# A change to a kernel

A Trainium2 kernel in Tile for eight cores. Each change is traced through the code before it is run; then its result is given, and at the end why.

## The inputs

From the reference program:

~~~python
kernel_name = 'mk_perceiver_d1_seqx_r4_af3934'
~~~

The reference program's inputs, by name, type and shape, before any split over the cores:

~~~text
x: bfloat16 [1, 128, 256]
ctx_1024: bfloat16 [1, 12544, 256]
L0_xattn_Wqkv: bfloat16 [768, 256]
L0_xattn_Wout: bfloat16 [256, 256]
L0_xattn_b_out: bfloat16 [256]
L0_xattn_Wgate: bfloat16 [256, 256]
L0_xattn_b_gate: bfloat16 [256]
L0_xattn_gamma: bfloat16 [256]
L0_xattn_beta: bfloat16 [256]
L0_attn_wq: bfloat16 [256, 256]
L0_attn_wk: bfloat16 [256, 256]
L0_attn_wv: bfloat16 [256, 256]
L0_attn_wo: bfloat16 [256, 256]
L0_attn_gq: bfloat16 [256]
L0_attn_gk: bfloat16 [256]
L0_attn_gv: bfloat16 [256]
L0_attn_go: bfloat16 [256]
L0_ffn_w1: bfloat16 [1024, 256]
L0_ffn_b1: bfloat16 [1024]
L0_ffn_w2: bfloat16 [256, 1024]
L0_ffn_b2: bfloat16 [256]
~~~

## The kernel

This version passes the check below. Lines that stand in the diff are not repeated here, as marked.

~~~python
import math
import numpy as np
import ml_dtypes
import concourse.bass as bass
import concourse.tile as tile
from concourse import mybir
BF = mybir.dt.bfloat16
F16 = mybir.dt.float16
F32 = mybir.dt.float32
A = mybir.AluOpType
F = mybir.ActivationFunctionType
AX = mybir.AxisListType
G8 = [list(range(8))]
NK = 1568
# ... lines 15 to 62 stand in the diff
    V, S, P, PE = nc.vector, nc.scalar, nc.gpsimd, nc.tensor
    pid = nc.sync.partition_id()
    with (
        tc.sbuf_pool(name="cst", bufs=1) as cp,
        tc.sbuf_pool(name="wrk", bufs=2) as wp,
        tc.psum_pool(name="ps", bufs=1) as pp,
    ):
        ctr = [0]
        def ct(shape, dt, name):
            return cp.tile(shape, dt, name=name)
        def bank():
            ctr[0] += 1
            return pp.tile([128, 512], F32, name=f"bk{ctr[0]}", tag="bk", bufs=3)
        def spair():
# ... lines 77 to 137 stand in the diff
        P.memset(ones1[:], 1.0)
        onesf = ct([128, 128], F32, "onesf")
        P.memset(onesf[:], 1.0)
        def rsqrt(out, in_, n):
            P.tensor_tensor(out=out, in0=in_, in1=nhalf[:, :n][:in_.shape[0]], op=A.pow)
# ... lines 143 to 206 stand in the diff
        s127 = ct([128, 4], F32, "s127")
        w1T = ct([128, 2, 8, 128], BF, "w1T")
        w2T = ct([128, 8, 256], BF, "w2T")
        def prep_out():
            pt = bank()[:].bitcast(BF)
            for c2 in range(2):
                for o2 in range(2):
                    transp(pt[:, c2 * 256 + o2 * 128:][:, :128], wout[:, o2, c2 * 128:(c2 + 1) * 128])
                    transp(pt[:, 512 + c2 * 256 + o2 * 128:][:, :128], wgate[:, o2, c2 * 128:(c2 + 1) * 128])
            V.tensor_scalar(woT[:, :, 0:256], pt[:, 0:512].rearrange("p (a b) -> p a b", a=2), 0.5, None, op0=A.mult)
            wgT = ct([128, 2, 256], BF, "wgT")
            V.tensor_copy(wgT[:].rearrange("p a b -> p (a b)"), pt[:, 512:1024])
            pg = bank()
            for c2 in range(2):
                for o2 in range(2):
                    PE.matmul(pg[:, c2 * 256:(c2 + 1) * 256], lhsT=wout[:, o2, c2 * 128:(c2 + 1) * 128], rhs=wgT[:, o2], start=(o2 == 0), stop=(o2 == 1))
            V.tensor_copy(woT[:, :, 256:512], pg[:].rearrange("p (a b) -> p a b", a=2))
            pb = bank()
            for o2 in range(2):
                PE.matmul(pb[0:1, 0:256], lhsT=boutc[:, o2:o2 + 1], rhs=wgT[:, o2], start=(o2 == 0), stop=(o2 == 1))
            V.tensor_scalar(brow[:, 0:256], bout[:], 0.5, None, op0=A.mult)
            V.tensor_tensor(out=brow[:, 256:512], in0=pb[0:1, 0:256], in1=bgate[:], op=A.add)
        invs = ct([128, 4], F32, "invs")
        def prep_scale():
            asum = ct([128, 4], F32, "asum")
            V.tensor_reduce(asum[:], w4[:].rearrange("p m t c -> p m (t c)"), axis=AX.X, op=A.add, apply_absolute_value=True)
            pb = bank()
            PE.matmul(pb[:, 0:4], lhsT=onesf[:], rhs=asum[:], start=True, stop=True)
            sw = ct([128, 4], F32, "sw")
            V.tensor_scalar(sw[:], pb[:, 0:4], 1.0 / 65536.0, 1e-5, op0=A.mult, op1=A.max)
            V.reciprocal(invs[:], sw[:])
            V.tensor_scalar(s127[:], sw[:], 1.0 / 127.0, None, op0=A.mult)
            V.tensor_scalar(s127[:, 0:1], s127[:, 0:1], 0.25, None, op0=A.mult)
        def prep_tern(m):
            t1 = wp.tile([128, 512], F16, name="tq1")
            P.tensor_scalar(t1[:], w4[:, m].rearrange("p t c -> p (t c)"), invs[:, m:m + 1], MAGIC, op0=A.mult, op1=A.add)
            t2 = wp.tile([128, 512], F16, name="tq2")
            V.tensor_scalar(t2[:], t1[:], MAGIC + 1.0, MAGIC - 1.0, op0=A.min, op1=A.max)
            t3 = wp.tile([128, 512], BF, name="tq3")
            V.tensor_scalar(t3[:], t2[:], MAGIC, None, op0=A.subtract)
            pt = bank()[:].bitcast(BF)
            for c2 in range(2):
                for o2 in range(2):
                    transp(pt[:, c2 * 256 + o2 * 128:][:, :128], t3[:, o2 * 256 + c2 * 128:][:, :128])
            V.tensor_copy(w4T[:, m].rearrange("p a b -> p (a b)"), pt[:, 0:512])
        al1 = ct([128, 8], F32, "al1")
        al2 = ct([128, 2], F32, "al2")
        bw1 = ct([128, 8, 256], BF, "bw1")
        bw2 = ct([128, 2, 1024], BF, "bw2")
        def prep_f1(hf):
            sl = slice(4 * hf, 4 * hf + 4)
            V.tensor_reduce(al1[:, sl], w1[:, sl], axis=AX.X, op=A.add, apply_absolute_value=True)
            S.activation(bw1[:, sl], w1[:, sl], F.Sign)
            V.tensor_scalar(al1[:, sl], al1[:, sl], 1.0 / 256.0, None, op0=A.mult)
            for t in range(4 * hf, 4 * hf + 4):
                V.tensor_scalar(bw1[:, t], bw1[:, t], al1[:, t:t + 1], None, op0=A.mult)
            for c2 in range(2):
                pt = bank()[:].bitcast(BF)
                for t in range(4):
                    transp(pt[:, t * 128:(t + 1) * 128], bw1[:, 4 * hf + t, c2 * 128:(c2 + 1) * 128])
                V.tensor_copy(w1T[:, c2, sl].rearrange("p a b -> p (a b)"), pt[:, 0:512])
        def prep_f2(d2):
            V.tensor_reduce(al2[:, d2:d2 + 1], w2[:, d2], axis=AX.X, op=A.add, apply_absolute_value=True)
            S.activation(bw2[:, d2], w2[:, d2], F.Sign)
            V.tensor_scalar(bw2[:, d2], bw2[:, d2], al2[:, d2:d2 + 1], 1.0 / 1024.0, op0=A.mult, op1=A.mult)
            pt = bank()[:].bitcast(BF)
# ... lines 273 to 365 stand in the diff
        with tc.collective(replica_groups=G8, shared_outs=[every[:]], sems=1) as cc:
            (recv,) = cc.sems
            inc = cc.remote_dma_broadcast_einops(every[:], mine[:], remote_sem=recv, repeat="R p f -> S p R f")
# ... lines 369 to 375 stand in the diff
        att = ct([128, 16, 16], BF, "att")
        V.tensor_tensor(out=att[:], in0=oh[:, :, 0:16], in1=rl[:].unsqueeze(2).broadcast_to([128, 16, 16]), op=A.mult)
        attf = att[:].rearrange("p h d -> p (h d)")
        pt = bank()[:].bitcast(BF)
        for c2 in range(2):
            transp(pt[:, c2 * 128:(c2 + 1) * 128], attf[:, c2 * 128:(c2 + 1) * 128])
        attT = ct([128, 2, 128], BF, "attT")
        V.tensor_copy(attT[:].rearrange("p a b -> p (a b)"), pt[:, 0:256])
        po = bank()
        PE.matmul(po[:], lhsT=ones1[:], rhs=brow[:], start=True, stop=False)
        for c2 in range(2):
            PE.matmul(po[:], lhsT=attT[:, c2], rhs=woT[:, c2], start=False, stop=(c2 == 1))
        th = ct([128, 256], F32, "th")
        S.activation(th[:], po[:, 256:512], F.Tanh, scale=0.5)
        dd = ct([128, 256], F32, "dd")
        V.tensor_tensor(out=dd[:], in0=po[:, 0:256], in1=resh[:], op=A.subtract)
        uu = ct([128, 256], F32, "uu")
        V.tensor_tensor(out=uu[:], in0=po[:, 0:256], in1=xres[:], op=A.add)
        x1 = ct([128, 256], F32, "x1")
        V.tensor_tensor(out=dd[:], in0=dd[:], in1=th[:], op=A.mult)
        V.tensor_tensor(out=x1[:], in0=dd[:], in1=uu[:], op=A.add)
        mv1 = ct([128, 2], F32, "mv1")
        stats(mv1[:], x1[:])
        v1 = ct([128, 1], F32, "v1")
        V.tensor_scalar(v1[:], mv1[:, 1:2], 1.0 + 1e-6, 1e-11, op0=A.mult, op1=A.add)
        r1 = ct([128, 1], F32, "r1")
        rsqrt(r1[:], v1[:], 1)
        def quant(xg, am, s, s127w, n, name):
            t = ct([128, n], F32, name + "t")
            V.tensor_scalar(t[:], am, s, 1e-5, op0=A.mult, op1=A.max)
            rc = ct([128, n], F32, name + "rc")
            V.reciprocal(rc[:], t[:])
            ef = ct([128, n], F32, name + "ef")
            V.tensor_scalar(ef[:], rc[:], s, 127.0, op0=A.mult, op1=A.mult)
            iv = ct([128, n], F32, name + "iv")
            V.tensor_tensor(out=iv[:], in0=t[:], in1=s127w, op=A.mult)
            y16 = ct([128, n, 256], F16, name + "y16")
            yq = ct([128, n, 256], BF, name + "yq")
            for m in range(n):
                V.tensor_scalar(y16[:, m], xg[:, m], ef[:, m:m + 1], MAGIC, op0=A.mult, op1=A.add)
                V.tensor_scalar(yq[:, m], y16[:, m], MAGIC, iv[:, m:m + 1], op0=A.subtract, op1=A.mult)
            return yq
        xg = ct([128, 3, 256], F32, "xg")
        am = ct([128, 3], F32, "am")
        for m in range(3):
            V.scalar_tensor_tensor(xg[:, m], in0=x1[:], scalar=mv1[:, 0:1], in1=gqkvo[:, m], op0=A.subtract, op1=A.mult)
            V.tensor_reduce(am[:, m:m + 1], xg[:, m], axis=AX.X, op=A.max, apply_absolute_value=True)
        yq = quant(xg, am[:], r1[:], s127[:, 0:3], 3, "q3")
        pt = bank()[:].bitcast(BF)
        for m in range(3):
            for c2 in range(2):
                transp(pt[:, (m * 2 + c2) * 128:][:, :128], yq[:, m, c2 * 128:(c2 + 1) * 128])
        yT = ct([128, 3, 2, 128], BF, "yT")
        for m in range(3):
            (V.tensor_copy if m != 1 else S.copy)(yT[:, m].rearrange("p a b -> p (a b)"), pt[:, m * 256:(m + 1) * 256])
        pq, pk, pv = bank(), bank(), bank()
        for o2 in range(2):
            for c2 in range(2):
                PE.matmul(pq[:, o2 * 128:(o2 + 1) * 128], lhsT=w4T[:, 0, c2, o2 * 128:(o2 + 1) * 128], rhs=yT[:, 0, c2], start=(c2 == 0), stop=(c2 == 1))
                PE.matmul(pk[:, o2 * 128:(o2 + 1) * 128], lhsT=w4T[:, 1, c2, o2 * 128:(o2 + 1) * 128], rhs=yT[:, 1, c2], start=(c2 == 0), stop=(c2 == 1))
        for c2 in range(2):
            PE.matmul(pv[:, 0:256], lhsT=yT[:, 2, c2], rhs=w4T[:, 2, c2], start=(c2 == 0), stop=(c2 == 1))
        qTm = ct([128, 2, 2, 128], BF, "qTm")
        kTs = ct([128, 2, 128], BF, "kTs")
        V.tensor_scalar(qTm[:, :, 0], pq[:, 0:256].rearrange("p (j q) -> p j q", j=2), pm[:, 0:1], None, op0=A.mult)
        S.activation(qTm[:, :, 1], pq[:, 0:256].rearrange("p (j q) -> p j q", j=2), F.Copy, scale=pm[:, 1:2])
        S.copy(kTs[:].rearrange("p j q -> p (j q)"), pk[:, 0:256])
        V2 = ct([128, 16, 17], BF, "V2")
        P.memset(V2[:, :, 16:17], 1.0)
        V.tensor_copy(V2[:, :, 0:16], pv[:, 0:256].rearrange("p (h d) -> p h d", d=16))
        O2 = pp.tile([128, 272], F32, name="O2", tag="O", bufs=1)
        first = True
# ... lines 448 to 454 stand in the diff
                    PE.matmul(sp[:, b, j * 256:(j + 1) * 256], lhsT=kTs[r0:r0 + 32, j], rhs=qTm[r0:r0 + 32, j].rearrange("p e q -> p (e q)"), start=False, stop=(j == 1))
            pb = wp.tile([128, 2, 512], BF, name="pb", bufs=4)
            S.activation(pb[:], sp[:], F.Exp)
            for b in range(2):
                for j in range(2):
                    for e in range(2):
                        h = 8 * j + 2 * (2 * ch + b) + e
                        PE.matmul(O2[:, h * 17:h * 17 + 17], lhsT=pb[:, b, (2 * j + e) * 128:][:, :128], rhs=V2[:, h], start=first, stop=(ch + b + j + e == 4))
                        first = False
        o2h = O2[:].rearrange("p (h d) -> p h d", d=17)
        rl2 = ct([128, 16], F32, "rl2")
        V.reciprocal(rl2[:], o2h[:, :, 16])
        yy = ct([128, 16, 16], F32, "yy")
        V.tensor_tensor(out=yy[:], in0=o2h[:, :, 0:16], in1=rl2[:].unsqueeze(2).broadcast_to([128, 16, 16]), op=A.mult)
        yyf = yy[:].rearrange("p h d -> p (h d)")
        ysq = ct([128, 256], F32, "ysq")
        ssq = ct([128, 1], F32, "ssq")
        S.activation(ysq[:], yyf, F.Square, accum_out=ssq[:])
        v2 = ct([128, 1], F32, "v2")
        V.tensor_scalar(v2[:], ssq[:], 1.0 / 256.0, 1e-6, op0=A.mult, op1=A.add)
        r2 = ct([128, 1], F32, "r2")
        rsqrt(r2[:], v2[:], 1)
        yg = ct([128, 1, 256], F32, "yg")
        am2 = ct([128, 1], F32, "am2")
        V.tensor_tensor(out=yg[:, 0], in0=yyf, in1=gqkvo[:, 3], op=A.mult)
        V.tensor_reduce(am2[:], yg[:, 0], axis=AX.X, op=A.max, apply_absolute_value=True)
        yo = quant(yg, am2[:], r2[:], s127[:, 3:4], 1, "q1")
        pt = bank()[:].bitcast(BF)
        for c2 in range(2):
            transp(pt[:, c2 * 128:(c2 + 1) * 128], yo[:, 0, c2 * 128:(c2 + 1) * 128])
        yoT = ct([128, 2, 128], BF, "yoT")
        V.tensor_copy(yoT[:].rearrange("p a b -> p (a b)"), pt[:, 0:256])
        pw = bank()
        for c2 in range(2):
            PE.matmul(pw[:, 0:256], lhsT=yoT[:, c2], rhs=w4T[:, 3, c2], start=(c2 == 0), stop=(c2 == 1))
        x2 = ct([128, 256], F32, "x2")
        V.tensor_tensor(out=x2[:], in0=pw[:, 0:256], in1=x1[:], op=A.add)
        mv2 = ct([128, 2], F32, "mv2")
        stats(mv2[:], x2[:])
        v3 = ct([128, 1], F32, "v3")
        V.tensor_scalar(v3[:], mv2[:, 1:2], 1e-5, None, op0=A.add)
        r3 = ct([128, 1], F32, "r3")
        rsqrt(r3[:], v3[:], 1)
        xf = ct([128, 256], BF, "xf")
        V.tensor_scalar(xf[:], x2[:], mv2[:, 0:1], r3[:], op0=A.subtract, op1=A.mult)
        pt = bank()[:].bitcast(BF)
        for c2 in range(2):
            transp(pt[:, c2 * 128:(c2 + 1) * 128], xf[:, c2 * 128:(c2 + 1) * 128])
        xfT = ct([128, 2, 128], BF, "xfT")
        V.tensor_copy(xfT[:].rearrange("p a b -> p (a b)"), pt[:, 0:256])
        hp = spair()
        hT = ct([128, 8, 128], BF, "hT")
        for b in range(2):
            PE.matmul(hp[:, b], lhsT=b1[:], rhs=sel[:, b * 512:(b + 1) * 512], start=True, stop=False)
            for t in range(4):
                for c2 in range(2):
                    PE.matmul(hp[:, b, t * 128:(t + 1) * 128], lhsT=w1T[:, c2, 4 * b + t], rhs=xfT[:, c2], start=False, stop=(t == 3 and c2 == 1))
            S.activation(hT[:, 4 * b:4 * b + 4].rearrange("p a b -> p (a b)"), hp[:, b], F.Gelu)
        pf = bank()
        PE.matmul(pf[:, 0:256], lhsT=ones1[:], rhs=b2[:], start=True, stop=False)
        for t in range(8):
            PE.matmul(pf[:, 0:256], lhsT=hT[:, t], rhs=w2T[:, t], start=False, stop=(t == 7))
        ob = ct([128, 256], BF, "ob")
        V.tensor_tensor(out=ob[:], in0=pf[:, 0:256], in1=x2[:], op=A.add)
        nc.sync.dma_start(out=outs[0][0], in_=ob[:])
~~~

## The check

Each version is built for the chip and then run in the instruction-level simulator with its race detector on. The run must end, and the outputs must be finite and agree with the reference within bounds. A version can fail by a data race, a semaphore race, a deadlock, NaN or inf, wrong values, a read of memory that it has not written, or a refusal by the build. The simulator fills memory that was never written with NaN and refuses most reads of bytes that still belong to an earlier tile. Tile gives a tile its slot at its first write; tiles of one tag take their slots in the order in which the code first writes them, while other ready work may be reordered; a deadlock over slots is found when the kernel is built.

## Change 1, to the kernel above

~~~diff
--- before.py
+++ after.py
@@ -15,48 +15,57 @@
 NT = 12
 MAGIC = 1536.0
 def input_shard_spec():
-    return {"ctx_1024": (None, ("core_a", "core_b", "hbm"), None)}
+    return {}
 def _tables():
+    b = ml_dtypes.bfloat16
     inv = 1.0 / 10000.0 ** (np.arange(0, 16, 2) / 16.0)
-    loc = np.concatenate([(np.arange(128)[None, :] * NT + np.arange(NT)[:, None]).reshape(-1), np.arange(NT * 128, NK)])
-    rope = np.zeros((8, 128, NK), np.float32)
+    p = np.arange(128)
+    loc = np.stack([(t // 6) * 768 + p * 6 + t % 6 for t in range(NT)], 1)
+    loct = np.arange(NT * 128, NK)
+    def cs(k):
+        ang = k[..., None] * inv
+        c, s = np.cos(ang), np.sin(ang)
+        return np.concatenate([s, s, c, c], -1)
+    def hat(k, nb):
+        pos = (k + 0.5) / 98.0 - 0.5
+        j0 = np.floor(pos)
+        n0 = (j0 + 1).astype(int) - nb
+        h = np.zeros(k.shape + (16,))
+        np.put_along_axis(h, n0[..., None], (1.0 - (pos - j0))[..., None], -1)
+        np.put_along_axis(h, n0[..., None] + 1, (pos - j0)[..., None], -1)
+        return h
+    pf = p.astype(np.float32)
+    d = np.abs(pf[None, :] - pf[:, None])
+    b128 = np.exp(-d * 0.1) - d * 0.05
+    core = np.zeros((8, 128, 448))
     for c in range(8):
-        ang = (NK * c + loc)[None, :] * inv[:, None]
-        cs, sn = np.cos(ang), np.sin(ang)
-        rope[c] = np.tile(np.concatenate([cs, cs, sn, sn]), (4, 1))
-    pos = (loc + 0.5) / 98.0 - 0.5
-    j0 = np.floor(pos)
-    fr = pos - j0
-    n0 = (j0 + 1).astype(int)
-    wt = np.zeros((32, NK), np.float32)
-    wt[n0, np.arange(NK)] = 1.0 - fr
-    wt[n0 + 1, np.arange(NK)] = fr
-    wt = np.tile(wt, (4, 1))
-    p = np.arange(128, dtype=np.float32)
-    d = np.abs(p[None, :] - p[:, None])
-    b128 = np.exp(-d * 0.1) - d * 0.05
-    bias = np.zeros((8, 32, 512), np.float32)
-    for c in range(8):
-        idx = np.clip(16 * c - 1 + np.arange(18), 0, 127)
-        bias[c, :18] = np.tile(b128[idx], (1, 4))
-    bias = np.tile(bias[:, None], (1, 4, 1, 1)).reshape(8 * 128, 512)
-    angq = np.arange(128)[:, None] * inv[None, :]
+        core[c, :, 0:384] = cs(NK * c + loc).reshape(128, 384)
+        core[c, 0:32, 384:416] = cs(NK * c + loct)
+        for g in range(2):
+            idx = np.clip(16 * c - 1 + 8 * g + np.arange(16), 0, 127)
+            core[c, :, 416 + 16 * g:432 + 16 * g] = b128[idx].T
+    cst = np.zeros((128, C_END), np.uint16)
+    def put(o, v):
+        v = np.ascontiguousarray(v).view(np.uint16)
+        cst[:v.shape[0], o:o + v.shape[1]] = v
+    put(C_IDB, np.eye(128).astype(b))
+    put(C_IDH, np.eye(128).astype(np.float16))
+    angq = p[:, None] * inv[None, :]
     cq, sq = np.cos(angq) * 0.25, np.sin(angq) * 0.25
-    ropeq = np.concatenate([cq, cq, -sq, sq], 1).astype(np.float32)
-    k = np.arange(128)
-    cm = np.where(k[:, None] > k[None, :], -30000.0, 0.0).astype(np.float32)
-    cm = np.tile(cm, (1, 4))
+    put(C_RQ, np.concatenate([cq, cq, -sq, sq], 1).astype(np.float32))
+    h12 = np.stack([hat(loc[:, t], 8 * (t // 6)) for t in range(NT)], 1)
+    put(C_HAT, h12.reshape(128, 192).astype(np.float16))
+    put(C_HTT, hat(loct, 8).astype(np.float16))
     pm = np.zeros((128, 2), np.float32)
-    pm[(k // 16) % 2 == 0, 0] = 1.0
-    pm[(k // 16) % 2 == 1, 1] = 1.0
+    pm[(p // 16) % 2 == 0, 0] = 1.0
+    pm[(p // 16) % 2 == 1, 1] = 1.0
+    put(C_PM, pm)
+    put(C_CM, np.where(p[:, None] > p[None, :], -30000.0, 0.0).astype(b))
     sel = np.zeros((8, 8, 128), np.float32)
     for i in range(8):
         sel[i, i] = 1.0
-    b = ml_dtypes.bfloat16
-    return dict(
-        rope=rope.reshape(1024, NK).astype(np.float16), wt=wt.astype(np.float16),
-        bias=bias.astype(np.float16), ropeq=ropeq, cm=cm.astype(b),
-        ident=np.eye(128, dtype=np.float32).astype(b), pm=pm, sel=sel.reshape(8, 1024).astype(b))
+    return dict(core=core.reshape(1024, 448).astype(np.float16), cst=cst.view(np.float16), sel=sel.reshape(8, 1024).astype(b))
+C_IDB, C_IDH, C_RQ, C_HAT, C_HTT, C_PM, C_CM, C_END = 0, 128, 256, 320, 512, 528, 532, 660
 def kernel(tc, ins, outs):
     nc = tc.nc
     T = {k: nc.inline_tensor(v, name="tab_" + k) for k, v in _tables().items()}
@@ -77,61 +86,63 @@
             ctr[0] += 1
             return pp.tile([128, 2, 512], F32, name=f"sp{ctr[0]}", tag="sp", bufs=2)
         ctx = ins["ctx_1024"][0]
+        x_sb = ct([128, 256], BF, "x_sb")
+        cst = ct([128, C_END], F16, "cst")
+        wqkv = ct([128, 6, 256], BF, "wqkv")
         cx = ct([128, NT, 256], BF, "cx")
         cxt = ct([32, 256], BF, "cxt")
-        cmain = ctx[0:NT * 128, :].rearrange("(p t) c -> p t c", t=NT)
-        x_sb = ct([128, 256], BF, "x_sb")
-        wqkv = ct([128, 6, 256], BF, "wqkv")
-        ident = ct([128, 128], BF, "ident")
-        rope = ct([128, NK], F16, "rope")
-        wt = ct([128, NK], F16, "wt")
-        bias = ct([128, 512], F16, "bias")
-        ropeq = ct([128, 32], F32, "ropeq")
-        gam = ct([128, 2], BF, "gam")
-        bet = ct([128, 2], BF, "bet")
+        core = ct([128, 448], F16, "core")
+        gb = ct([128, 2, 2], BF, "gb")
+        w4 = ct([128, 4, 2, 256], BF, "w4")
+        wout = ct([128, 2, 256], BF, "wout")
+        wgate = ct([128, 2, 256], BF, "wgate")
+        w1 = ct([128, 8, 256], BF, "w1")
+        w2 = ct([128, 2, 1024], BF, "w2")
+        b1 = ct([8, 128], BF, "b1")
+        b2 = ct([1, 256], BF, "b2")
+        bout = ct([1, 256], BF, "bout")
+        boutc = ct([128, 2], BF, "boutc")
+        bgate = ct([1, 256], BF, "bgate")
+        gqkvo = ct([128, 4, 256], BF, "gqkvo")
+        sel = ct([8, 1024], BF, "sel")
+        ident = cst[:, C_IDB:C_IDB + 128].bitcast(BF)
+        identh = cst[:, C_IDH:C_IDH + 128]
+        ropeq = cst[:, C_RQ:C_RQ + 64].bitcast(F32)
+        hat = cst[:, C_HAT:C_HAT + 192].rearrange("p (t n) -> p t n", n=16)
+        hatt = cst[0:32, C_HTT:C_HTT + 16]
+        pm = cst[:, C_PM:C_PM + 4].bitcast(F32)
+        cm = cst[:, C_CM:C_CM + 128].bitcast(BF)
+        cs = core[:, 0:384].rearrange("p (t s d) -> p t s d", s=2, d=16)
+        cst_t = core[0:32, 384:416].rearrange("p (s d) -> p s d", s=2)
+        bq = core[:, 416:448].rearrange("p (g n) -> p g n", g=2)
+        gam, bet = gb[:, 0], gb[:, 1]
+        def cload(eng, t0, n):
+            g, o = t0 // 6, t0 % 6
+            eng.dma_start(out=cx[:, t0:t0 + n], in_=ctx[bass.ds(pid * NK + 768 * g, 768), :].rearrange("(p t) c -> p t c", t=6)[:, o:o + n])
         nc.scalar.dma_start(out=x_sb[:], in_=ins["x"][0])
-        nc.sync.dma_start(out=cx[:, 0:2], in_=cmain[:, 0:2])
+        nc.scalar.dma_start(out=cst[:], in_=T["cst"][:, :])
         nc.scalar.dma_start(out=wqkv[:], in_=ins["L0_xattn_Wqkv"][:, :].rearrange("(t p) c -> p t c", p=128))
-        nc.sync.dma_start(out=ident[:], in_=T["ident"][:, :])
-        nc.sync.dma_start(out=gam[:], in_=ins["L0_xattn_gamma"][:].rearrange("(t p) -> p t", p=128))
-        nc.sync.dma_start(out=bet[:], in_=ins["L0_xattn_beta"][:].rearrange("(t p) -> p t", p=128))
-        nc.scalar.dma_start(out=ropeq[:], in_=T["ropeq"][:, :])
-        nc.sync.dma_start(out=rope[:], in_=T["rope"][bass.ds(pid * 128, 128), :])
-        nc.sync.dma_start(out=bias[:], in_=T["bias"][bass.ds(pid * 128, 128), :])
-        nc.scalar.dma_start(out=wt[:], in_=T["wt"][:, :])
-        nc.sync.dma_start(out=cx[:, 2:6], in_=cmain[:, 2:6])
-        nc.scalar.dma_start(out=cx[:, 6:12], in_=cmain[:, 6:12])
-        nc.scalar.dma_start(out=cxt[:], in_=ctx[NT * 128:NK, :])
-        cm = ct([128, 512], BF, "cm")
-        nc.sync.dma_start(out=cm[:], in_=T["cm"][:, :])
-        pm = ct([128, 2], F32, "pm")
-        nc.sync.dma_start(out=pm[:], in_=T["pm"][:, :])
-        sel = ct([8, 1024], BF, "sel")
-        nc.sync.dma_start(out=sel[:], in_=T["sel"][:, :])
-        w4 = ct([128, 4, 2, 256], BF, "w4")
+        cload(nc.sync, 0, 2)
+        nc.sync.dma_start(out=gb[:, 0], in_=ins["L0_xattn_gamma"][:].rearrange("(t p) -> p t", p=128))
+        nc.sync.dma_start(out=gb[:, 1], in_=ins["L0_xattn_beta"][:].rearrange("(t p) -> p t", p=128))
+        nc.sync.dma_start(out=core[:], in_=T["core"][bass.ds(pid * 128, 128), :])
+        cload(nc.sync, 2, 4)
+        cload(nc.sync, 6, 6)
+        nc.sync.dma_start(out=cxt[:], in_=ctx[bass.ds(pid * NK + NT * 128, 32), :])
+        nc.sync.dma_start(out=wout[:], in_=ins["L0_xattn_Wout"][:, :].rearrange("(t p) c -> p t c", p=128))
+        nc.sync.dma_start(out=wgate[:], in_=ins["L0_xattn_Wgate"][:, :].rearrange("(t p) c -> p t c", p=128))
+        nc.sync.dma_start(out=boutc[:], in_=ins["L0_xattn_b_out"][:].rearrange("(t p) -> p t", p=128))
+        nc.sync.dma_start(out=bout[:], in_=ins["L0_xattn_b_out"][:].rearrange("(o p) -> o p", o=1))
+        nc.sync.dma_start(out=bgate[:], in_=ins["L0_xattn_b_gate"][:].rearrange("(o p) -> o p", o=1))
         for m, n in enumerate(("wq", "wk", "wv", "wo")):
             nc.sync.dma_start(out=w4[:, m], in_=ins["L0_attn_" + n][:, :].rearrange("(t p) c -> p t c", p=128))
-        wout = ct([128, 2, 256], BF, "wout")
-        wgate = ct([128, 2, 256], BF, "wgate")
-        nc.scalar.dma_start(out=wout[:], in_=ins["L0_xattn_Wout"][:, :].rearrange("(t p) c -> p t c", p=128))
-        nc.scalar.dma_start(out=wgate[:], in_=ins["L0_xattn_Wgate"][:, :].rearrange("(t p) c -> p t c", p=128))
-        w1 = ct([128, 8, 256], BF, "w1")
-        w2 = ct([128, 2, 1024], BF, "w2")
-        nc.scalar.dma_start(out=w1[:], in_=ins["L0_ffn_w1"][:, :].rearrange("(t p) c -> p t c", p=128))
-        nc.scalar.dma_start(out=w2[:], in_=ins["L0_ffn_w2"][:, :].rearrange("(t p) c -> p t c", p=128))
-        b1 = ct([8, 128], BF, "b1")
-        nc.sync.dma_start(out=b1[:], in_=ins["L0_ffn_b1"][:].rearrange("(t p) -> t p", p=128))
-        b2 = ct([1, 256], BF, "b2")
-        nc.sync.dma_start(out=b2[:], in_=ins["L0_ffn_b2"][:].rearrange("(o p) -> o p", o=1))
-        bout = ct([1, 256], BF, "bout")
-        nc.sync.dma_start(out=bout[:], in_=ins["L0_xattn_b_out"][:].rearrange("(o p) -> o p", o=1))
-        boutc = ct([128, 2], BF, "boutc")
-        nc.sync.dma_start(out=boutc[:], in_=ins["L0_xattn_b_out"][:].rearrange("(t p) -> p t", p=128))
-        bgate = ct([1, 256], BF, "bgate")
-        nc.sync.dma_start(out=bgate[:], in_=ins["L0_xattn_b_gate"][:].rearrange("(o p) -> o p", o=1))
-        gqkvo = ct([128, 4, 256], BF, "gqkvo")
+        nc.sync.dma_start(out=w1[:], in_=ins["L0_ffn_w1"][:, :].rearrange("(t p) c -> p t c", p=128))
+        nc.sync.dma_start(out=w2[:], in_=ins["L0_ffn_w2"][:, :].rearrange("(t p) c -> p t c", p=128))
         for m, n in enumerate(("gq", "gk", "gv", "go")):
             nc.sync.dma_start(out=gqkvo[:, m], in_=ins["L0_attn_" + n][:].rearrange("(o p) -> o p", o=1).broadcast_to([128, 256]))
+        nc.sync.dma_start(out=sel[:], in_=T["sel"][:, :])
+        nc.sync.dma_start(out=b1[:], in_=ins["L0_ffn_b1"][:].rearrange("(t p) -> t p", p=128))
+        nc.sync.dma_start(out=b2[:], in_=ins["L0_ffn_b2"][:].rearrange("(o p) -> o p", o=1))
         nhalf = ct([128, 4], F32, "nhalf")
         P.memset(nhalf[:], -0.5)
         ones1 = ct([1, 128], BF, "ones1")
@@ -143,64 +154,6 @@
         def transp(out, in_):
             k = in_.shape[0]
             PE.transpose(out, in_, ident[:k, :k])
-        wkT = ct([128, 2, 16, 32], BF, "wkT")
-        wvT = ct([128, 2, 256], BF, "wvT")
-        wqT = ct([128, 2, 256], BF, "wqT")
-        for c2 in range(2):
-            pt = bank()[:].bitcast(BF)
-            for m in range(6):
-                transp(pt[:, m * 128:(m + 1) * 128], wqkv[:, m, c2 * 128:(c2 + 1) * 128])
-            kt = pt[:, 256:512].rearrange("p (h d) -> p h d", d=16)
-            S.copy(wqT[:, c2], pt[:, 0:256])
-            V.tensor_copy(wkT[:, c2, :, 0:16], kt)
-            V.tensor_scalar(wkT[:, c2, :, 16:24], kt[:, :, 8:16], -1.0, None, op0=A.mult)
-            V.tensor_copy(wkT[:, c2, :, 24:32], kt[:, :, 0:8])
-            S.copy(wvT[:, c2], pt[:, 512:768])
-        def stats(dst, src, np_=128):
-            st = wp.tile([128, 6], F32, name="st", bufs=6)
-            V.bn_stats(st[:np_], src)
-            V.bn_aggr(dst, st[:np_])
-        mvx = ct([128, 2], F32, "mvx")
-        stats(mvx[:], x_sb[:])
-        vv = ct([128, 2], F32, "vv")
-        V.tensor_scalar(vv[:, 0:1], mvx[:, 1:2], 1.0 + 1e-5, 1e-10, op0=A.mult, op1=A.add)
-        V.tensor_scalar(vv[:, 1:2], mvx[:, 1:2], 1e-5, None, op0=A.add)
-        rx = ct([128, 2], F32, "rx")
-        rsqrt(rx[:], vv[:], 2)
-        xq = ct([128, 256], BF, "xq")
-        V.tensor_scalar(xq[:], x_sb[:], mvx[:, 0:1], rx[:, 0:1], op0=A.subtract, op1=A.mult)
-        rxh = ct([128, 1], F32, "rxh")
-        V.tensor_scalar(rxh[:], rx[:, 1:2], 0.5, None, op0=A.mult)
-        resh = ct([128, 256], F32, "resh")
-        V.tensor_scalar(resh[:], x_sb[:], mvx[:, 0:1], rxh[:], op0=A.subtract, op1=A.mult)
-        xres = ct([128, 256], F32, "xres")
-        V.tensor_tensor(out=xres[:], in0=x_sb[:], in1=resh[:], op=A.add)
-        pt = bank()[:].bitcast(BF)
-        xqT = ct([128, 2, 128], BF, "xqT")
-        for c2 in range(2):
-            transp(pt[:, c2 * 128:(c2 + 1) * 128], xq[:, c2 * 128:(c2 + 1) * 128])
-        for c2 in range(2):
-            V.tensor_scalar(xqT[:, c2], pt[:, c2 * 128:(c2 + 1) * 128], gam[:, c2:c2 + 1], bet[:, c2:c2 + 1], op0=A.mult, op1=A.add)
-        qp = bank()
-        for c2 in range(2):
-            PE.matmul(qp[:, 0:256], lhsT=xqT[:, c2], rhs=wqT[:, c2], start=(c2 == 0), stop=(c2 == 1))
-        qh = qp[:, 0:256].rearrange("p (h d) -> p h d", d=16)
-        ra = ct([128, 16, 16], F32, "ra")
-        rb = ct([128, 16, 16], F32, "rb")
-        cosq = ropeq[:, 0:16].unsqueeze(1).broadcast_to([128, 16, 16])
-        snq = ropeq[:, 16:24].unsqueeze(1).broadcast_to([128, 16, 8])
-        spq = ropeq[:, 24:32].unsqueeze(1).broadcast_to([128, 16, 8])
-        V.tensor_tensor(out=ra[:], in0=qh, in1=cosq, op=A.mult)
-        V.tensor_tensor(out=rb[:, :, 0:8], in0=qh[:, :, 8:16], in1=snq, op=A.mult)
-        V.tensor_tensor(out=rb[:, :, 8:16], in0=qh[:, :, 0:8], in1=spq, op=A.mult)
-        qd = ct([128, 16, 32], BF, "qd")
-        V.tensor_tensor(out=qd[:, :, 0:16], in0=ra[:], in1=rb[:], op=A.add)
-        V.tensor_tensor(out=qd[:, :, 16:32], in0=ra[:], in1=rb[:], op=A.add)
-        pt = bank()[:].bitcast(BF)
-        for g in range(4):
-            transp(pt[:, g * 128:(g + 1) * 128], qd[:, 4 * g:4 * g + 4].rearrange("p h d -> p (h d)"))
-        QT = ct([128, 4, 128], BF, "QT")
-        S.copy(QT[:].rearrange("p g q -> p (g q)"), pt[:, 0:512])
         woT = ct([128, 2, 512], BF, "woT")
         brow = ct([1, 512], BF, "brow")
         w4T = ct([128, 4, 2, 256], BF, "w4T")
@@ -273,93 +226,238 @@
             for t in range(8):
                 transp(pt[:, t * 128:(t + 1) * 128], bw2[:, d2, t * 128:(t + 1) * 128])
             V.tensor_copy(w2T[:, :, d2 * 128:(d2 + 1) * 128], pt[:].rearrange("p (a b) -> p a b", a=8))
+        def prep_q():
+            V.tensor_tensor(out=qd[:, 1, :, 0:16], in0=ra[:], in1=rb[:], op=A.add)
+            mkqt(1)
+            V.tensor_scalar(rxh[:], rx[:, 1:2], 0.5, None, op0=A.mult)
+            V.tensor_scalar(resh[:], x_sb[:], mvx[:, 0:1], rxh[:], op0=A.subtract, op1=A.mult)
+            P.tensor_tensor(out=xres[:], in0=x_sb[:], in1=resh[:], op=A.add)
         prep = [prep_out, prep_scale, lambda: prep_tern(0), lambda: prep_tern(1), lambda: prep_tern(2), lambda: prep_tern(3),
                 lambda: prep_f1(0), lambda: prep_f1(1), lambda: prep_f2(0), lambda: prep_f2(1)]
+        def transph(out, in_):
+            k = in_.shape[0]
+            PE.transpose(out, in_, identh[:k, :k])
+        def stats(dst, src, np_=128):
+            st = wp.tile([128, 6], F32, name="st", bufs=6)
+            V.bn_stats(st[:np_], src)
+            V.bn_aggr(dst, st[:np_])
+        kd = ct([128, NT, 16, 32], F16, "kd")
+        kdt = ct([32, 16, 32], F16, "kdt")
+        wkv = ct([128, 2, 768], BF, "wkv")
+        wqT = ct([128, 2, 256], BF, "wqT")
+        qd = ct([128, 2, 16, 32], F16, "qd")
+        QT = ct([128, 2, 4, 128], F16, "QT")
         O = pp.tile([128, 272], F32, name="O", tag="O", bufs=1)
-        def front(tl, n, xin):
-            mv = wp.tile([128, 2, 2], F32, name="mv", bufs=3)
-            for j in range(tl):
-                stats(mv[:n, j], xin(j), n)
-            va = wp.tile([128, 2], F32, name="va", bufs=3)
-            V.tensor_scalar(va[:n, :tl], mv[:n, :tl, 1], 1e-5, None, op0=A.add)
-            rr = wp.tile([128, 2], F32, name="rr", bufs=3)
-            rsqrt(rr[:n, :tl], va[:n, :tl], tl)
-            nm = wp.tile([128, 2], F32, name="nm", bufs=3)
-            V.scalar_tensor_tensor(nm[:n, :tl], in0=mv[:n, :tl, 0], scalar=-1.0, in1=rr[:n, :tl], op0=A.mult, op1=A.mult)
-            xn = wp.tile([128, 2, 256], BF, name="xn", bufs=3)
-            for j in range(tl):
-                P.tensor_scalar(xn[:n, j], xin(j), rr[:n, j:j + 1], nm[:n, j:j + 1], op0=A.mult, op1=A.add)
-            pt = bank()[:].bitcast(BF)
-            for c2 in range(2):
-                for j in range(tl):
-                    transp(pt[:, c2 * 256 + j * n:][:, :n], xn[:n, j, c2 * 128:(c2 + 1) * 128])
-            xT = wp.tile([128, 2, 256], BF, name="xT", bufs=3)
-            for c2 in range(2):
-                V.tensor_scalar(xT[:, c2, :tl * n], pt[:, c2 * 256:][:, :tl * n], gam[:, c2:c2 + 1], bet[:, c2:c2 + 1], op0=A.mult, op1=A.add)
-            return xT
-        def kproj(xT, nk, col):
-            KT = wp.tile([128, 4, 256], BF, name="KT", bufs=3)
-            for j in range(2):
-                kp = bank()
-                for g in (2 * j, 2 * j + 1):
+        mvs, rrs, nms, xns, pts, xTs, KTs, VVs, kps, pbs = {}, {}, {}, {}, {}, {}, {}, {}, {}, {}
+        def nkeys(t):
+            return 32 if t == NT else 128
+        def tiles_of(u):
+            return [NT] if u == 6 else [2 * u, 2 * u + 1]
+        def xin(t):
+            return cxt[:] if t == NT else cx[:, t]
+        def st_stats(t):
+            u, n = t // 2, nkeys(t)
+            if t % 2 == 0:
+                mvs[u] = wp.tile([128, 2, 2], F32, name="mv", bufs=4)
+            stats(mvs[u][:n, t % 2], xin(t), n)
+            if t % 2 == 1 or t == NT:
+                w = len(tiles_of(u))
+                va = wp.tile([128, 2], F32, name="va", bufs=4)
+                V.tensor_scalar(va[:n, :w], mvs[u][:n, :w, 1], 1e-5, None, op0=A.add)
+                rrs[u] = wp.tile([128, 2], F32, name="rr", bufs=4)
+                rsqrt(rrs[u][:n, :w], va[:n, :w], w)
+        def st_nm(u):
+            n, w = nkeys(2 * u), len(tiles_of(u))
+            nms[u] = wp.tile([128, 2], F32, name="nm", bufs=4)
+            V.scalar_tensor_tensor(nms[u][:n, :w], in0=mvs[u][:n, :w, 0], scalar=-1.0, in1=rrs[u][:n, :w], op0=A.mult, op1=A.mult)
+        def st_norm(u, eng):
+            n = nkeys(2 * u)
+            xns[u] = wp.tile([128, 2, 256], BF, name="xn", bufs=3)
+            for j, t in enumerate(tiles_of(u)):
+                if eng is V:
+                    V.tensor_scalar(xns[u][:n, j], xin(t), mvs[u][:n, j, 0:1], rrs[u][:n, j:j + 1], op0=A.subtract, op1=A.mult)
+                else:
+                    P.tensor_scalar(xns[u][:n, j], xin(t), rrs[u][:n, j:j + 1], nms[u][:n, j:j + 1], op0=A.mult, op1=A.add)
+        def st_lnt(u):
+            n = nkeys(2 * u)
+            pts[u] = bank()[:].bitcast(BF)
+            for c2 in range(2):
+                for j in range(len(tiles_of(u))):
+                    transp(pts[u][:, c2 * 256 + j * n:][:, :n], xns[u][:n, j, c2 * 128:(c2 + 1) * 128])
+        def st_xT(u):
+            w = nkeys(2 * u) * len(tiles_of(u))
+            xTs[u] = wp.tile([128, 2, 256], BF, name="xT", bufs=3)
+            for c2 in range(2):
+                V.tensor_scalar(xTs[u][:, c2, :w], pts[u][:, c2 * 256:][:, :w], gamf[:, c2:c2 + 1], betf[:, c2:c2 + 1], op0=A.mult, op1=A.add)
+        def st_k(t):
+            u, j, n = t // 2, t % 2, nkeys(t)
+            kp = kps[t] = bank()
+            for c2 in range(2):
+                PE.matmul(kp[:n, :], lhsT=xTs[u][:, c2, j * 128:j * 128 + n], rhs=wkv[:, c2, 0:512], start=(c2 == 0), stop=(c2 == 1))
+        def st_rope(t):
+            n = nkeys(t)
+            pr = wp.tile([128, 2, 16, 16], F16, name="pr", bufs=3)
+            tab = (cst_t if t == NT else cs[:, t]).unsqueeze(2).broadcast_to([n, 2, 16, 16])
+            V.tensor_tensor(out=pr[:n], in0=kps[t][:n, :].rearrange("p (s h d) -> p s h d", s=2, d=16), in1=tab, op=A.mult)
+            dst = kdt[:, :, 0:16] if t == NT else kd[:, t, :, 0:16]
+            (V if t < 2 else P).tensor_tensor(out=dst, in0=pr[:n, 0], in1=pr[:n, 1], op=A.add)
+        def st_v(t):
+            u, j = t // 2, t % 2
+            vp = bank()
+            if t == NT:
+                for g in range(4):
                     for c2 in range(2):
-                        PE.matmul(kp[:, (g % 2) * nk:][:, :nk], lhsT=wkT[:, c2, 4 * g:4 * g + 4].rearrange("p h d -> p (h d)"), rhs=xT[:, c2, :nk], start=(c2 == 0), stop=(c2 == 1))
-                V.tensor_tensor(out=KT[:, 2 * j:2 * j + 2, :nk], in0=kp[:, 0:2 * nk].rearrange("p (g k) -> p g k", g=2),
-                                in1=rope[:, col:col + nk].unsqueeze(1).broadcast_to([128, 2, nk]), op=A.mult)
-            return KT
-        for pr in range(6):
-            xT = front(2, 128, lambda j: cx[:, 2 * pr + j])
-            KT = kproj(xT, 256, pr * 256)
-            vp = bank()
-            for j in range(2):
-                for c2 in range(2):
-                    PE.matmul(vp[:, j * 256:(j + 1) * 256], lhsT=xT[:, c2, j * 128:(j + 1) * 128], rhs=wvT[:, c2], start=(c2 == 0), stop=(c2 == 1))
-            VV = wp.tile([128, 2, 16, 17], BF, name="VV", bufs=3)
-            P.memset(VV[:, :, :, 16:17], 1.0)
-            V.tensor_copy(VV[:, :, :, 0:16], vp[:].rearrange("p (j h d) -> p j h d", j=2, d=16))
-            for j in range(2):
-                col = (2 * pr + j) * 128
-                for ch in range(2):
-                    sp = spair()
+                        PE.matmul(vp[32 * g:32 * g + 32, 0:64], lhsT=xTs[u][:, c2, 0:32], rhs=wkv[:, c2, 512 + 64 * g:576 + 64 * g], start=(c2 == 0), stop=(c2 == 1))
+                for g in range(4):
+                    S.copy(VT[32 * g:32 * g + 32, 4 * g:4 * g + 4, 0:16], vp[32 * g:32 * g + 32, 0:64].rearrange("p (h d) -> p h d", d=16))
+                return
+            for c2 in range(2):
+                PE.matmul(vp[:, 0:256], lhsT=xTs[u][:, c2, j * 128:(j + 1) * 128], rhs=wkv[:, c2, 512:768], start=(c2 == 0), stop=(c2 == 1))
+            S.copy(VV[:, t % 4, :, 0:16], vp[:, 0:256].rearrange("p (h d) -> p h d", d=16))
+        def st_kt(t):
+            n = nkeys(t)
+            pt = bank()[:].bitcast(F16)
+            src = kdt if t == NT else kd[:, t]
+            for g in range(4):
+                transph(pt[:, g * n:(g + 1) * n], src[:, 4 * g:4 * g + 4].rearrange("p h d -> p (h d)"))
+            KTs[t] = wp.tile([128, 4, 128], F16, name="KT", bufs=3)
+            V.tensor_copy(KTs[t][:, :, 0:n], pt[:, 0:4 * n].rearrange("p (g k) -> p g k", g=4))
+        def st_s(t):
+            gi = min(t // 6, 1)
+            pbs[t] = []
+            for ch in range(2):
+                sp = spair()
+                for g in range(4):
                     for b in range(2):
                         r0 = 32 * (2 * ch + b)
-                        PE.matmul(sp[:, b], lhsT=wt[r0:r0 + 32, col:col + 128], rhs=bias[r0:r0 + 32, :], start=True, stop=False)
-                    for g in range(4):
-                        for b in range(2):
-                            r0 = 32 * (2 * ch + b)
-                            PE.matmul(sp[:, b, g * 128:(g + 1) * 128], lhsT=KT[r0:r0 + 32, g, j * 128:(j + 1) * 128], rhs=QT[r0:r0 + 32, g, :], start=False, stop=(g == 3))
-                    pb = wp.tile([128, 2, 512], BF, name="pb", bufs=4)
-                    S.activation(pb[:], sp[:], F.Exp)
-                    for g in range(4):
-                        for b in range(2):
-                            h = 4 * g + 2 * ch + b
-                            PE.matmul(O[:, h * 17:h * 17 + 17], lhsT=pb[:, b, g * 128:(g + 1) * 128], rhs=VV[:, j, h, :], start=(pr + j + ch + g + b == 0), stop=False)
-            for _ in range(2):
-                if prep:
-                    prep.pop(0)()
-        xT = front(1, 32, lambda j: cxt[:])
-        KT = kproj(xT, 32, NT * 128)
-        vp = bank()
-        for g in range(4):
-            for c2 in range(2):
-                PE.matmul(vp[32 * g:32 * g + 32, 0:64], lhsT=xT[:, c2, 0:32], rhs=wvT[:, c2, 64 * g:64 * g + 64], start=(c2 == 0), stop=(c2 == 1))
+                        if t == NT:
+                            PE.matmul(sp[32 * g:32 * g + 32, b, 0:128], lhsT=KTs[t][r0:r0 + 32, g, 0:32], rhs=QT[r0:r0 + 32, gi, g, :], start=True, stop=True, tile_position=(r0, 32 * g))
+                        else:
+                            PE.matmul(sp[:, b, g * 128:(g + 1) * 128], lhsT=KTs[t][r0:r0 + 32, g, :], rhs=QT[r0:r0 + 32, gi, g, :], start=(g == 0), stop=(g == 3))
+                pb = wp.tile([128, 2, 512], BF, name="pb", bufs=4)
+                w = 128 if t == NT else 512
+                S.activation(pb[:, :, 0:w], sp[:, :, 0:w], F.Exp)
+                pbs[t].append(pb)
+        def st_pv(t):
+            for ch in range(2):
+                pb = pbs[t][ch]
+                if t == NT:
+                    for b in range(2):
+                        i = 2 * ch + b
+                        PE.matmul(O[:].rearrange("p (g i d) -> p g i d", g=4, i=4)[:, :, i], lhsT=pb[:, b, 0:128], rhs=VT[:].rearrange("p (g i) d -> p g i d", i=4)[:, :, i], start=False, stop=(i == 3))
+                    continue
+                for g in range(4):
+                    for b in range(2):
+                        h = 4 * g + 2 * ch + b
+                        PE.matmul(O[:, h * 17:h * 17 + 17], lhsT=pb[:, b, g * 128:(g + 1) * 128], rhs=VV[:, t % 4, h, :], start=(t + ch + g + b == 0), stop=False)
+        VV = ct([128, 4, 16, 17], BF, "VV")
         VT = ct([128, 16, 17], BF, "VT")
+        dmy = ct([1, 2], F32, "dmy")
+        gamf = ct([128, 2], F32, "gamf")
+        betf = ct([128, 2], F32, "betf")
+        S.activation(dmy[:, 0:1], nhalf[0:1, 0:1], F.Exp)
+        P.memset(VV[:, :, :, 16:17], 1.0)
         P.memset(VT[:], 0.0)
         for g in range(4):
             P.memset(VT[32 * g:32 * g + 32, 4 * g:4 * g + 4, 16:17], 1.0)
-            V.tensor_copy(VT[32 * g:32 * g + 32, 4 * g:4 * g + 4, 0:16], vp[32 * g:32 * g + 32, 0:64].rearrange("p (h d) -> p h d", d=16))
-        for ch in range(2):
-            sp = spair()
-            for g in range(4):
-                for b in range(2):
-                    r0 = 32 * (2 * ch + b)
-                    PE.matmul(sp[32 * g:32 * g + 32, b, 0:128], lhsT=wt[r0:r0 + 32, NT * 128:NK], rhs=bias[r0:r0 + 32, 0:128], start=True, stop=False, tile_position=(r0, 32 * g))
-                    PE.matmul(sp[32 * g:32 * g + 32, b, 0:128], lhsT=KT[r0:r0 + 32, g, 0:32], rhs=QT[r0:r0 + 32, g, :], start=False, stop=True, tile_position=(r0, 32 * g))
-            pb = wp.tile([128, 2, 128], BF, name="pbt", bufs=2)
-            S.activation(pb[:], sp[:, :, 0:128], F.Exp)
-            for b in range(2):
-                i = 2 * ch + b
-                PE.matmul(O[:].rearrange("p (g i d) -> p g i d", g=4, i=4)[:, :, i], lhsT=pb[:, b], rhs=VT[:].rearrange("p (g i) d -> p g i d", i=4)[:, :, i], start=False, stop=(i == 3))
+        mvx = ct([128, 2], F32, "mvx")
+        vv = ct([128, 2], F32, "vv")
+        rx = ct([128, 2], F32, "rx")
+        rxh = ct([128, 1], F32, "rxh")
+        xq = ct([128, 256], BF, "xq")
+        resh = ct([128, 256], F32, "resh")
+        xres = ct([128, 256], F32, "xres")
+        xqT = ct([128, 2, 128], BF, "xqT")
+        stats(mvx[:], x_sb[:])
+        V.tensor_scalar(vv[:, 0:1], mvx[:, 1:2], 1.0 + 1e-5, 1e-10, op0=A.mult, op1=A.add)
+        V.tensor_scalar(vv[:, 1:2], mvx[:, 1:2], 1e-5, None, op0=A.add)
+        rsqrt(rx[:], vv[:], 2)
+        st_stats(0)
+        st_stats(1)
+        V.tensor_scalar(xq[:], x_sb[:], mvx[:, 0:1], rx[:, 0:1], op0=A.subtract, op1=A.mult)
+        V.tensor_copy(gamf[:], gam)
+        V.tensor_copy(betf[:], bet)
+        ptq = bank()[:].bitcast(BF)
+        for c2 in range(2):
+            transp(ptq[:, c2 * 128:(c2 + 1) * 128], xq[:, c2 * 128:(c2 + 1) * 128])
+        for c2 in range(2):
+            V.tensor_scalar(xqT[:, c2], ptq[:, c2 * 128:(c2 + 1) * 128], gamf[:, c2:c2 + 1], betf[:, c2:c2 + 1], op0=A.mult, op1=A.add)
+        for t in (0, 1):
+            P.tensor_copy(kd[:, t, :, 16:32], hat[:, t].unsqueeze(1).broadcast_to([128, 16, 16]))
+        st_norm(0, V)
+        for c2 in range(2):
+            pt = bank()[:].bitcast(BF)
+            for m in range(6):
+                transp(pt[:, m * 128:(m + 1) * 128], wqkv[:, m, c2 * 128:(c2 + 1) * 128])
+            kt = pt[:, 256:512].rearrange("p (h d) -> p h d", d=16)
+            k2 = wkv[:, c2, 0:256].rearrange("p (h d) -> p h d", d=16)
+            S.copy(wqT[:, c2], pt[:, 0:256])
+            V.tensor_copy(wkv[:, c2, 256:768], pt[:, 256:768])
+            S.activation(k2[:, :, 0:8], kt[:, :, 8:16], F.Copy, scale=-1.0)
+            S.copy(k2[:, :, 8:16], kt[:, :, 0:8])
+        st_lnt(0)
+        st_xT(0)
+        qp = bank()
+        for c2 in range(2):
+            PE.matmul(qp[:, 0:256], lhsT=xqT[:, c2], rhs=wqT[:, c2], start=(c2 == 0), stop=(c2 == 1))
+        st_k(0)
+        qh = qp[:, 0:256].rearrange("p (h d) -> p h d", d=16)
+        ra = ct([128, 16, 16], F32, "ra")
+        rb = ct([128, 16, 16], F32, "rb")
+        V.tensor_tensor(out=ra[:], in0=qh, in1=ropeq[:, 0:16].unsqueeze(1).broadcast_to([128, 16, 16]), op=A.mult)
+        V.tensor_tensor(out=rb[:, :, 0:8], in0=qh[:, :, 8:16], in1=ropeq[:, 16:24].unsqueeze(1).broadcast_to([128, 16, 8]), op=A.mult)
+        V.tensor_tensor(out=rb[:, :, 8:16], in0=qh[:, :, 0:8], in1=ropeq[:, 24:32].unsqueeze(1).broadcast_to([128, 16, 8]), op=A.mult)
+        st_rope(0)
+        for g in range(2):
+            P.tensor_copy(qd[:, g, :, 16:32], bq[:, g].unsqueeze(1).broadcast_to([128, 16, 16]))
+        V.tensor_tensor(out=qd[:, 0, :, 0:16], in0=ra[:], in1=rb[:], op=A.add)
+        st_k(1)
+        st_v(0)
+        st_kt(0)
+        st_v(1)
+        def mkqt(g):
+            pt = bank()[:].bitcast(F16)
+            for i in range(4):
+                transph(pt[:, i * 128:(i + 1) * 128], qd[:, g, 4 * i:4 * i + 4].rearrange("p h d -> p (h d)"))
+            (V.tensor_copy if g else S.copy)(QT[:, g].rearrange("p g q -> p (g q)"), pt[:, 0:512])
+        mkqt(0)
+        st_rope(1)
+        st_stats(2)
+        st_stats(3)
+        st_nm(1)
+        st_norm(1, V)
+        st_lnt(1)
+        st_xT(1)
+        for t in range(2, NT):
+            P.tensor_copy(kd[:, t, :, 16:32], hat[:, t].unsqueeze(1).broadcast_to([128, 16, 16]))
+            if t == 3:
+                st_stats(4)
+                st_stats(5)
+        P.tensor_copy(kdt[:, :, 16:32], hatt.unsqueeze(1).broadcast_to([32, 16, 16]))
+        fill = [prep_q] + prep
+        for t in range(NT + 2):
+            if t % 2 == 0 and 2 <= t // 2 + 1 <= 6:
+                st_xT(t // 2 + 1)
+            if t <= NT:
+                st_s(t)
+            if t >= 1:
+                st_pv(t - 1)
+            if t % 2 == 0 and 2 <= t // 2 + 2 <= 6:
+                st_nm(t // 2 + 2)
+                st_norm(t // 2 + 2, P)
+            if t + 1 <= NT:
+                st_kt(t + 1)
+            if t + 2 <= NT:
+                st_k(t + 2)
+                st_rope(t + 2)
+                st_v(t + 2)
+            if t % 2 == 1 and 2 <= (t + 3) // 2 <= 6:
+                st_lnt((t + 3) // 2)
+            if t + 6 <= NT:
+                st_stats(t + 6)
+            for _ in range(2 if t % 2 else 1):
+                if fill:
+                    fill.pop(0)()
         mine = ct([128, 272], BF, "mine")
         V.tensor_copy(mine[:], O[:])
         every = ct([128, 8, 272], BF, "every")
@@ -369,7 +467,7 @@
             cc.wait_inc(recv, inc, acquire=[every[:]])
         os_ = bank()
         for r in range(8):
-            PE.matmul(os_[:, 0:272], lhsT=ident[:], rhs=every[:, r], start=(r == 0), stop=(r == 7))
+            PE.matmul(os_[:, 0:272], lhsT=ident, rhs=every[:, r], start=(r == 0), stop=(r == 7))
         oh = os_[:, 0:272].rearrange("p (h d) -> p h d", d=17)
         rl = ct([128, 16], F32, "rl")
         V.reciprocal(rl[:], oh[:, :, 16])
@@ -448,7 +546,7 @@
         for ch in range(2):
             sp = spair()
             for b in range(2):
-                PE.matmul(sp[:, b], lhsT=ident[:], rhs=cm[:], start=True, stop=False)
+                PE.matmul(sp[:, b], lhsT=ident, rhs=cm.unsqueeze(1).broadcast_to([128, 4, 128]), start=True, stop=False)
             for j in range(2):
                 for b in range(2):
                     r0 = 32 * (2 * ch + b)
~~~

### Trace

1. The diff, in order.
 - `input_shard_spec` returns `{}`, so each core holds the whole ctx.
 - `_tables` packs `core` [1024,448] F16, `cst` [128,660] F16 bits and `sel`.
 - Loads: new tiles `cst`, `core`, `gb`, views by `bitcast`, and `cload` with `pid * NK + 768 * g`.
 - The old q/weight prologue is removed.
 - `prep_q`, `transph` and the staged functions replace `front`/`kproj`: tags mv, va, rr, nm, xn, xT, pr, KT, pb, PSUM tag bk, tiles `kd`, `kdt`, `qd`, `QT`, a four-slot `VV`.
 - A software pipeline runs over t=0..13.
 - `ident` becomes an AP, and `cm` is broadcast as a moving operand.

2. Ctx rows: does a core read its own keys? The old spec split axis 1 in eight and tables used `NK * c`, so the full length is 12544. `cload(6,6)` gives g=1, o=0: rows pid*1568+768 to +1535. The tail starts at pid*1568+1536 with 32 rows. For pid=7 the end is 12544, in bounds. Key of (p,t) is 768*(t//6)+6p+t%6, exactly `loc`. All pid-dependent DMAs are on `nc.sync`, whose `partition_id` supplied pid.

3. Constant packing: 128+128+64+192+16+4+128 = 660 matches the constants. F32 views start at F16 offsets 256 and 528, so they are 4-byte aligned, and the row pitch of 660 is even. `hatt` reads only rows 0..31. Some low halves of the F32 cosines form NaN patterns when taken as F16. Is any instruction reading them as F16? `ropeq` and `pm` are read as F32; only the DMA moves them under the F16 name, as bytes. Whether a copy is inspected for NaN is not printed; it remains a small risk.

4. Hat window: for g=0, pos runs -0.495 to 7.33, so n0 is 0..8 and n0+1 at most 9. For g=1, keys 768..1535 give j0+1 = 8..16, minus 8: 0..8. The tail gives j0=15, n0=8. All fit in 16. `idx` is `16*c - 1 + 8*g + n`, the same bias row as the old index n+8g. Bias goes in `qd[..,16:32]`, unscaled, while the 0.25 sits in `ropeq`. The product adds q·k and the interpolated bias, as before.

5. Rope: `wkv` columns 0:256 hold (-k[8:16], k[0:8]), 256:512 hold k, 512:768 hold v, since `pt[:, 256:768]` is k then v. `cs` stores sin first, then cos; `pr[:,0]` is rotated*sin and `pr[:,1]` is k*cos. The sum is correct. Only one input is in PSUM. GpSimd adds SBUF `pr` halves only.

6. Score banks. `sp[:, b, ...]` has `start=(g == 0)`, no full-bank first matmul. Does g=1 accumulate on stale data? The Trainium skill's PSUM page says a starting matmul clears the whole bank in the quadrants written; g=0 has M=128, so all four, and later columns find clear bits and overwrite. In one bank all four matmuls of a ch have the same r0, so row tiles do not mix; b selects another bank. For t=12 each (g,b) writes its own quadrant with start=True, and the Exp reads exactly `0:128` on 128 partitions, all written. `pb[:, b, 0:128]` is what `st_pv` reads.

7. `O`: the start is only at t=ch=g=b=0, the first `st_pv`. Tail keys sit on 32g+k, with `VT` zero outside its own heads; memset covers it and `S.copy` fills 0:16.

8. `VV` ring: at t, `st_v(t+2)` writes slot (t+2)%4, last read by `st_pv(t-2)`, issued in trip t-1. At t=2 slot 0 is rewritten after `st_pv(0)` in trip 1. The ones column is never touched. No reader comes after its overwriter.

9. Stage order. t=0: `st_s(0)` needs `KTs[0]`, `QT[:,0]`, both from the prologue; `st_norm(2)` needs stats 4 and 5, done in the hat loop; `st_k(2)` needs `xTs[1]`; stats(6). t=1: `st_lnt(2)`; t=2: `st_xT(2)` before `st_k(4)`. t=6: `st_s(6)` needs `QT[:,1]`, made by `prep_q` popped at t=0, whose bias half was copied in the prologue. t=8: `st_norm(6)` after stats(12) of t=6. t=9: lnt(6); t=10: xT(6), k(12), rope(12), v(12); t=11: kt(12), reading `kdt` filled by rope and hat; t=12: s(12); t=13: pv(12). The fill list has 11 entries, emptied by t=7.

10. Slots of bk (3): can the waits form a circle? Prologue order: ptq, two weight banks, lnt0, qp, kp0, kp1, vp0, kt0, vp1, QT, lnt1. vp1 needs a slot of kp1, vp0 or kt0; `st_rope(1)`, kp1's reader, stands after vp1 and mkqt(0) in the code. It is a Vector instruction depending on kp1, `core` and a fresh `pr` slot; nothing of vp1 feeds it. It is therefore ready work that moves ahead. At t=1 lnt(2) is followed by prep_out's three banks; lnt(2)'s bank is held until `st_xT(2)`, which depends only on lnt(2), `gamf`, `betf` and a third xT slot. At t=5, lnt(4) behaves alike: xT(4) can take the slot of xT(1), whose last reader `st_v(3)` is already earlier in tag order. Neither dependency returns to a later bank's writer.

11. Other tags: pb, 4 slots: s(t) takes two while pv(t-1) holds two; s(t+1) follows pv(t-1). KT 3 holds two. mv, rr: 4, with mv(4) at t=2 after u=0 is finished. nm(1) is written and never read, harmless. PSUM: bk 3 + sp 4 + O 1 = 8 banks.

12. Transposes: F16 input, `identh` and F16 PSUM view agree; BF ones use `ident`. For k=32, `identh[:32,:32]`. Counts are even with unit step, as the PSUM page's 2-byte pairing requires. PSUM read-outs cover only written columns: `st_xT` with w=256 or 32.

13. `cm.unsqueeze(1).broadcast_to([128,4,128])` against `sp[:, b]` of [128,512]: 512 elements both, step 0 in a read. Shape ranks differ; the Trainium skill does not say whether a builder minds. Mask values still repeat per 128 columns like the old tile.

14. SBUF: `kd` adds 12 KiB per partition while rope, wt, bias go; growth is small. `dmy` is never read. `gamf`, `betf` are copied before `xqT` and `st_xT`.

15. Weighing: no certain fault was met. The riskiest access is vp1's slot against kp1, closed by `st_rope(1)` needing nothing from vp1; after it come the packed F16 bits and the rank of the `cm` operand. The forecast is that the version passes.

Verdict before the run: it passes the check (chance of passing: 80 in 100).

### Result

The version produced NaN or inf.

~~~text
concourse.bass_interp.WorkerFailure: Worker process crashed during simulation: 1 (exit code 1), 2 (exit code 1), 3 (exit code 1), 5 (exit code 1), 6 (exit code 1), 7 (exit code 1), 8 (exit code 1)
Worker 1 raised bass_rust.NonfiniteError: tab_cst has 214 nan elements, 0.2533143939393939%
(The other workers' errors are in this exception's `raised`, and on stderr.)
~~~

## Why change 1 failed

Another version passed the same check. Against the failing version:

~~~diff
--- before.py
+++ after.py
@@ -64,7 +64,7 @@
     sel = np.zeros((8, 8, 128), np.float32)
     for i in range(8):
         sel[i, i] = 1.0
-    return dict(core=core.reshape(1024, 448).astype(np.float16), cst=cst.view(np.float16), sel=sel.reshape(8, 1024).astype(b))
+    return dict(core=core.reshape(1024, 448).astype(np.float16), cst=cst, sel=sel.reshape(8, 1024).astype(b))
 C_IDB, C_IDH, C_RQ, C_HAT, C_HTT, C_PM, C_CM, C_END = 0, 128, 256, 320, 512, 528, 532, 660
 def kernel(tc, ins, outs):
     nc = tc.nc
@@ -87,7 +87,7 @@
             return pp.tile([128, 2, 512], F32, name=f"sp{ctr[0]}", tag="sp", bufs=2)
         ctx = ins["ctx_1024"][0]
         x_sb = ct([128, 256], BF, "x_sb")
-        cst = ct([128, C_END], F16, "cst")
+        cst = ct([128, C_END], mybir.dt.uint16, "cst")
         wqkv = ct([128, 6, 256], BF, "wqkv")
         cx = ct([128, NT, 256], BF, "cx")
         cxt = ct([32, 256], BF, "cxt")
@@ -106,10 +106,10 @@
         gqkvo = ct([128, 4, 256], BF, "gqkvo")
         sel = ct([8, 1024], BF, "sel")
         ident = cst[:, C_IDB:C_IDB + 128].bitcast(BF)
-        identh = cst[:, C_IDH:C_IDH + 128]
+        identh = cst[:, C_IDH:C_IDH + 128].bitcast(F16)
         ropeq = cst[:, C_RQ:C_RQ + 64].bitcast(F32)
-        hat = cst[:, C_HAT:C_HAT + 192].rearrange("p (t n) -> p t n", n=16)
-        hatt = cst[0:32, C_HTT:C_HTT + 16]
+        hat = cst[:, C_HAT:C_HAT + 192].bitcast(F16).rearrange("p (t n) -> p t n", n=16)
+        hatt = cst[0:32, C_HTT:C_HTT + 16].bitcast(F16)
         pm = cst[:, C_PM:C_PM + 4].bitcast(F32)
         cm = cst[:, C_CM:C_CM + 128].bitcast(BF)
         cs = core[:, 0:384].rearrange("p (t s d) -> p t s d", s=2, d=16)
~~~

The message names `tab_cst`, the inline table, with 214 NaN elements. 128 × 660 = 84480 elements, and 214/84480 is the reported 0.2533 %. `put` stores each constant's raw 16-bit words in a uint16 array, and `cst=cst.view(np.float16)` then declares them all F16. The `C_RQ` field holds F32 cosines and sines, so every low half becomes an arbitrary F16 pattern; exponent bits all one with a nonzero mantissa read as NaN. At p=1 and the lowest frequency, 0.25·cos is one ulp under 0.25, 0x3E7FFFFF, whose low half 0xFFFF is a NaN. The other fields give finite F16 patterns. An even count fits, since `[cq, cq, -sq, sq]` repeats each low half. The message lists no positions, but with every other field finite the 214 can lie only in `C_RQ`.

The rule follows from the message and the repair together: the simulator tests the source of a DMA load like this one, in the dtype of the view through which it is read; the load of `cst` reads `T["cst"][:, :]` with no bitcast, so as F16, whatever dtype later instructions read the bytes in. In the repair, `cst=cst` and the uint16 tile remove the float label; the added `.bitcast(F16)` views restore `identh`, `hat` and `hatt`. The bytes do not change, so this corrects the typing and stops the check rather than altering a result.

On a chip the uncast DMA would move the same bytes and `ropeq` would read them as F32, so only the checker objects (not run).

The trace in hindsight. Step 3 reached the place and closed it wrongly. It saw that low halves form F16 NaN patterns, then reasoned "only the DMA moves them under the F16 name, as bytes" and left "a small risk". It noted that the text does not say whether a copy is inspected for NaN, and weighed that open question as if a NaN mattered only where an instruction computes with it. The printed code had `cst.view(np.float16)` beside `.astype(np.float32)` in `put(C_RQ, ...)`, and the failure list names "NaN or inf" without limiting it to the outputs; the one word 0x3E7FFFFF would have shown that such a NaN is certain on every schedule. Step 15 then ranked the bits behind a slot question, although they do not depend on order.

The column total of 660, the fill list emptied by t=7, the `VV` ring and the bank total of 8 hold. The slot and `cm` rank doubts of steps 10 and 13 name lines that the passing version keeps.

To carry over. When a change packs constants of several dtypes into one table, take the dtype of each view through which a DMA or an instruction reads it (the declared dtype where there is no bitcast) and test whether any word read is a NaN pattern in it; F32 halves read through a 16-bit float view can be, so an integer carrier with bitcast views avoids it.
